# A change to a kernel

A Trainium2 kernel in raw Bass. Each change is traced through the code before it is run; then its result is given, and at the end why.

## The inputs

From the reference program:

~~~python
kernel_name = 'mk_metaformer_d1_conv_nchw256_r4_a75307'
~~~

The reference program's inputs, by name, type and shape:

~~~text
x: float32 [32, 64, 56, 56]
L0_conv_weight: float32 [64, 64, 3, 3]
L0_conv_gamma: float32 [64]
L0_conv_beta: float32 [64]
L0_ffn_Wr: float32 [64, 8]
L0_ffn_br: float32 [8]
L0_ffn_W1: float32 [8, 64, 64]
L0_ffn_b1: float32 [8, 64]
L0_ffn_g1: float32 [8, 64]
L0_ffn_be1: float32 [8, 64]
L0_ffn_m1: float32 [8, 64]
L0_ffn_v1: float32 [8, 64]
L0_ffn_W2: float32 [8, 64, 64]
L0_ffn_b2: float32 [8, 64]
L0_ffn_g2: float32 [8, 64]
L0_ffn_be2: float32 [8, 64]
L0_ffn_m2: float32 [8, 64]
L0_ffn_v2: float32 [8, 64]
L0_ffn_Wo: float32 [8, 64, 64]
L0_ffn_bo: float32 [8, 64]
~~~

## The kernel

This version passes the check below. Parts that the changes do not touch are left out, as marked.

~~~python
from contextlib import ExitStack
import concourse.bass as bass
from concourse import mybir
F32 = mybir.dt.float32
F32R = mybir.dt.float32r
F16 = mybir.dt.float16
BF16 = mybir.dt.bfloat16
I32 = mybir.dt.int32
ALU = mybir.AluOpType
ACT = mybir.ActivationFunctionType
AX = mybir.AxisListType
P = 128
B, C, H, W = 32, 64, 56, 56
E = 8
PAIRS = E // 2
RP = H // 2
KERNEL = 3
TAPS = KERNEL * KERNEL
GA = 4
KG = RP // GA
NA = KG * W
TWOS = B // 2
XRING = 2
SRING = 2
TILES = ((0, 0), (1, 1), (0, 1), (1, 0))
STEPS = 2
G = 4
BG = B // G
NG = BG * W
QUADS = E // 4
UNITS = G * QUADS
POINTS = 6
LN_EPS, BN1_EPS, BNF_EPS = 1e-5, 1e-5, 1e-3
EXP_MASK = 0x7F800000
SQRT2 = 2.0 ** 0.5
class Schedule:
    def __init__(self, t, x1, centre, power, var, root, square, inv, logits, gate, turn, wb):
        self.t, self.x1, self.centre, self.power = t, x1, centre, power
        self.var, self.root, self.square, self.inv = var, root, square, inv
        self.logits, self.gate, self.turn, self.wb = logits, gate, turn, wb
def metaformer_kernel(nc, x, cw, gamma, beta, Wr, br, W1, b1, g1, be1, m1, v1, W2, b2, g2, be2, m2, v2, Wo, bo, out):
    with ExitStack() as ctx:
        def sb(name, shape, dt, to=ctx):
            return to.enter_context(nc.sbuf_tensor(name, shape, dt))
        def sem(name):
            return ctx.enter_context(nc.semaphore(name))
# ... lines 47 to 51 left out
        to_half = sb("to_half", [C, 2, C], F32)
# ... lines 53 to 62 left out
        wr = sb("wr", [P, E], F32)
# ... lines 64 to 68 left out
        wT = sb("wT", [C, W], F32)
        bn = sb("bn", [P, 31], F32)
        SCALE, OFFSET, SW, OFFSET1 = bn[:, 0:1], bn[:, 1:2], bn[:, 2:3], bn[:, 16:17]
        OLD_MEAN, OLD, NEW, MEANS, MEAN, MINUS_MEAN = bn[:, 17:18], bn[:, 18:20], bn[:, 20:22], bn[:, 22:23], bn[:, 12:13], bn[:, 30:31]
# ... lines 73 to 94 left out
        t = sb("t", [P, G, NG], F32)
        xc = sb("xc", [P, 2, STEPS, 2, NG], F32)
        spread = sb("spread", [P, STEPS, 2, NG], F32)
        rs = sb("rs", [P, NG], F32)
        sq = sb("sq", [P, NG], F32)
        vareps = sb("vareps", [P, NG], F32)
        upper = sb("upper", [P, NG], F32)
        xin = sb("xin", [P, 2, B, W], F32)
        placed = sb("placed", [C, PAIRS * 2, W], F32)
        feat2 = sb("feat2", [P, 2, NG], F32)
        feat = sb("feat", [P, 2, W], F32)
        gate = sb("gate", [W, 2, E], F32)
        gate_e = sb("gate_e", [W, 2, E], F32)
        gate_s = sb("gate_s", [W, 2, 2], F32)
        wb = sb("wb", [P, 2, PAIRS, 2, W], F32)
        gconst = sb("gconst", [P, 2, W], F32)
        rs_rows = nc.dram_tensor("rs_rows", [2, 2, STEPS, 2, NG], F32).ap()
        ps = ctx.enter_context(nc.psum_tensor("ps", [P, 8, 512], F32))
        L1_BANKS, L2_BANKS, ACC_BANKS, FIRST_BANKS = 0, (2, 4), 6, (4, 0)
        s_cw = sem("s_cw")
        s_ffn = sem("s_ffn")
        s_w2 = sem("s_w2")
        s_const = sem("s_const")
        s_zero = sem("s_zero")
        s_dve = sem("s_dve")
        f_pool = sem("f_pool")
        f_act = sem("f_act")
        f_dve = sem("f_dve")
        s_act = sem("s_act")
        s_pe = sem("s_pe")
# ... lines 125 to 133 left out
        s_bn = sem("s_bn")
        x_loaded = [sem(f"x_loaded{p}") for p in range(STEPS)]
        t_done = sem("t_done")
        x1_done = sem("x1_done")
        centre_done = sem("centre_done")
        xc_kept = sem("xc_kept")
        xc_done = sem("xc_done")
        var_done = sem("var_done")
        var_read = sem("var_read")
        root_steps = sem("root_steps")
        root_done = sem("root_done")
        rs_done = sem("rs_done")
        d_rs = sem("d_rs")
        rs_kept = sem("rs_kept")
        first_spread = sem("first_spread")
        rb_loaded = [sem(f"rb_loaded{p}") for p in range(STEPS)]
        u_done = [sem(f"u_done{p}") for p in range(STEPS)]
        feat_done = sem("feat_done")
        logits_done = sem("logits_done")
        gate_sub = sem("gate_sub")
        gate_exp = sem("gate_exp")
        gate_done = sem("gate_done")
        logits_read = sem("logits_read")
        wT_full = sem("wT_full")
        wT_done = sem("wT_done")
        placed_done = sem("placed_done")
        wb_full = sem("wb_full")
        wb_done = sem("wb_done")
        g_full = sem("g_full")
        g_done = sem("g_done")
# ... lines 164 to 168 left out
        z2_full = [sem(f"z2_full{i}") for i in range(2)]
        v_done = [sem(f"v_done{i}") for i in range(2)]
        centre_free = sem("centre_free")
        logits_free = sem("logits_free")
# ... lines 173 to 182 left out
        RING2 = 2
        A_BANKS, CONV_BANKS = (0, 2), (4, 6)
        N_CW, N_W2, N_FFN = 4, 3, 29
        def xa_slot(m):
            return m % XRING
        N_XA = 64
        LATE = 2
        NEW_SHARE = LATE / TWOS
        FOLD_VAR = 3
        FOLD_ALL = 34
        HALVES = POINTS * UNITS
        STEADY = Schedule(
            t=(12, 15, 18, 21), x1=(20, 24, 26, 32), centre=(31, 43), power=(33, 45),
            var=52, root=54, square=57, inv=(60, 62), logits=87, gate=90, turn=93, wb=95)
        AHEAD = Schedule(
            t=(0, 0, 0, 0), x1=(0, 0, 0, 0), centre=(), power=(),
            var=3, root=3, square=3, inv=(3, 3), logits=5, gate=6, turn=7, wb=8)
        def places_at(when, h):
            return [g for g in range(len(when)) if when[g] == h]
        def body_of_chunks(chunk):
            for k in range(RP):
                chunk(k, k % 2, k == 0, min(RP - 1 - k, 2))
        def prep_point(prep, k, s, left, half):
            if left:
                prep(STEADY, k + 1, 1 - s, half + HALVES)
            if left > 1:
                prep(STEADY, k + 2, s, half)
        with nc.Block() as block:
            @block.sync
            def _(sp):
                for s in stored:
                    sp.sem_inc(s, 16)
                for h in range(2):
                    sp.dma_start(cwt[64 * h:64 * h + 64], cw).then_inc(s_cw, 16)
                    sp.dma_start(gb[64 * h:64 * h + 64, 0:1], gamma.rearrange("(c o) -> c o", o=1)).then_inc(s_cw, 16)
                def load_images(m):
                    if m >= XRING:
                        sp.wait_ge(a_centred, GA * (m - XRING) + GA)
                    for n in range(2):
                        for h in range(2):
                            xb = x[2 * m + (n ^ h), :, RP * h:RP * h + RP, :].rearrange("c k w -> c (k w)")
                            sp.dma_start(xa[64 * h:64 * h + 64, xa_slot(m), n].rearrange("p g e -> p (g e)"), xb).then_inc(s_xa[xa_slot(m)], 16)
                for m in range(TWOS):
                    load_images(m)
                def load_half(q, s, p):
                    images = slice(2 * BG * p, 2 * BG * p + 2 * BG)
                    for h in range(2):
                        sp.dma_start(xin[64 * h:64 * h + 64, s, images], x[images, :, RP * h + q, :].rearrange("b c w -> c b w")).then_inc(x_loaded[p], 16)
                sp.wait_ge(a_stats, 1)
                for q in range(2):
                    for p in range(STEPS):
                        if q:
                            sp.wait_ge(x_loaded[p], 32)
                        load_half(q, q, p)
                def spread_rs(q, s):
                    sp.wait_ge(rs_done, q + 1)
                    for i in range(2 * STEPS):
                        sp.dma_start(rs_rows[s, :, i // 2, i % 2], rs[32 * i:32 * i + 2, :]).then_inc(rs_kept, 16)
                    sp.wait_ge(rs_kept, 32 * STEPS * q)
                    for p in range(STEPS):
                        for h in range(2):
                            sp.dma_start(spread[64 * h:64 * h + 64, p],
                                         rs_rows[s, h, p:p + 1].broadcast_to([C, 2, NG])).then_inc(rb_loaded[p], 16)
                def store(k, g):
                    images = slice(BG * g, BG * g + BG)
                    sp.wait_ge(sum_done, G * k + g + 1)
                    for h in range(2):
                        sp.dma_start(out[images, :, RP * h + k, :].rearrange("b c w -> c b w"),
                                     o[64 * h:64 * h + 64, images]).then_inc(stored[g], 16)
                def chunk(k, s, first, left):
                    if left > 1:
                        sp.wait_ge(x1g_done, G * k + 2)
                        load_half(k + 2, s, 0)
                    if not first:
                        store(k - 1, G - 1)
                    if left > 1:
                        sp.wait_ge(x1g_done, G * k + G)
                        load_half(k + 2, s, 1)
                    if left:
                        spread_rs(k + 1, 1 - s)
                    for g in range(G - 1):
                        store(k, g)
                    if not left:
                        store(k, G - 1)
                body_of_chunks(chunk)
                for s in stored:
                    sp.wait_ge(s, 32 * RP + 16)
            @block.gpsimd
            def _(pool):
                for s, n in (*((u, 1) for u in u_done), (feat_done, 1)):
                    pool.sem_inc(s, n)
                nc.gpsimd.memset(ident[:], 0.0).then_inc(s_const, 1)
                nc.gpsimd.memset(halves[:], 0.0).then_inc(s_const, 1)
                nc.gpsimd.memset(ones64[:], 0.0)
# ... lines 277 to 292 left out
                for i, vec in enumerate((g1, v1, g2, v2)):
                    dma(rows[:, i, :], vec.rearrange("(o e) h -> o (e h)", o=1).broadcast_to([P, E * C])).then_inc(s_ffn, 16)
                for i, vec in enumerate((g1, v1, b1, m1, be1)):
                    dma(cols[:, i, 0, :], vec.rearrange("(q two) h -> (two h) q", two=2), allow_slow_non_contiguous=True).then_inc(s_ffn, 16)
                for i, vec in enumerate((g2, v2, b2, m2, be2)):
                    for hi in range(2):
                        dma(cols[64 * hi:64 * hi + 64, i, 1, :], vec.rearrange("(t n) h -> t h n", t=2)[hi], allow_slow_non_contiguous=True).then_inc(s_ffn, 16)
                for hi in range(2):
                    dma(wraw[64 * hi:64 * hi + 64], W1.rearrange("e d h -> d e h")).then_inc(s_ffn, 16)
                    dma(wo[64 * hi:64 * hi + 64], Wo.rearrange("(t n) h c -> t h n c", t=2)[hi]).then_inc(s_ffn, 16)
                dma(gb[0:64, 1:2], beta.rearrange("(c o) -> c o", o=1)).then_inc(s_ffn, 16)
                dma(gb[64:128, 1:2], beta.rearrange("(c o) -> c o", o=1)).then_inc(s_ffn, 16)
                for hi in range(2):
                    dma(brb[:, hi, :], br.rearrange("(o e) -> o e", o=1).broadcast_to([W, E])).then_inc(s_ffn, 16)
                dma(w2raw[:], W2.rearrange("(q two) h k -> (two h) q k", two=2)).then_inc(s_w2, 16)
                pool.wait_ge(s_zero, 2)
                for hi in range(2):
                    dma(wr[64 * hi:64 * hi + 64, :], Wr).then_inc(s_ffn, 16)
                    dma(expert_const[E * hi:E * hi + E, 64 * hi:64 * hi + 64], bo).then_inc(s_w2, 16)
                T = nc.gpsimd
                count = [0]
                def step(ins):
                    count[0] += 1
                    ins.then_inc(f_pool, 1)
                    pool.wait_ge(f_pool, count[0])
                def inverse_root(var, first):
                    step(T.tensor_tensor(var, var, first, ALU.mult))
                    step(T.tensor_tensor(var, var, first, ALU.mult))
                    step(T.tensor_scalar(var, var, -0.5, 1.5, ALU.mult, ALU.add))
                    step(T.tensor_tensor(first, first, var, ALU.mult))
                def row(i):
                    return rows[:, i, :]
                def col(i):
                    return cols[:, i].rearrange("p a q -> p (a q)")
# ... lines 327 to 355 left out
                def norm(q, s, p):
                    pool.wait_ge(rb_loaded[p], 32 * q)
                    nc.gpsimd.tensor_tensor(xc[:, s, p], xc[:, s, p], spread[:, p], ALU.mult).then_inc(u_done[p], 1)
                FEAT_STEPS = 3
                def feature(q, s):
                    for p in range(STEPS):
                        pool.wait_ge(u_done[p], q + 2)
                    pool.wait_ge(logits_done, q + 1)
                    nc.gpsimd.tensor_tensor(feat2[:], xc[:, s, 0], xc[:, s, 1], ALU.add).then_inc(p_feat, 1)
                    for n, half in enumerate((NG // 2, NG // 4)):
                        pool.wait_ge(p_feat, FEAT_STEPS * q - FEAT_STEPS + n + 1)
                        nc.gpsimd.tensor_tensor(feat2[:, :, 0:half], feat2[:, :, 0:half], feat2[:, :, half:2 * half], ALU.add).then_inc(p_feat, 1)
                    pool.wait_ge(p_feat, FEAT_STEPS * q)
                    nc.gpsimd.tensor_tensor(feat[:], feat2[:, :, 0:W], feat2[:, :, W:2 * W], ALU.add).then_inc(feat_done, 1)
                def add_const(k, s, g):
                    if g == 0:
                        pool.wait_ge(g_done, k + 1)
                    pool.wait_ge(stored[g], 32 * k + 16)
                    images = slice(BG * g, BG * g + BG)
                    nc.gpsimd.tensor_tensor(o[:, images, :], xin[:, s, images, :], gconst[:, s:s + 1, :].broadcast_to([P, BG, W]),
                                            ALU.add).then_inc(x1g_done, 1)
                def add_upper(k, g):
                    pool.wait_ge(upper_done, G * k + g + 2)
                    pool.wait_ge(out_done, G * k + g + 2)
                    og = o[:, BG * g:BG * g + BG, :].rearrange("p b w -> p (b w)")
                    nc.gpsimd.tensor_tensor(og, og, upper[:], ALU.add).then_inc(sum_done, 1)
                def chunk(k, s, first, left):
                    for g in range(G - 1):
                        add_const(k, s, g)
                    if not first:
                        add_upper(k - 1, G - 1)
                    add_const(k, s, G - 1)
                    add_upper(k, 0)
                    if left:
                        for p in range(STEPS):
                            norm(k + 1, 1 - s, p)
                        feature(k + 1, 1 - s)
                    add_upper(k, 1)
                    add_upper(k, 2)
                    if not left:
                        add_upper(k, G - 1)
                body_of_chunks(chunk)
            @block.tensor
            def _(pe):
# ... lines 400 to 407 left out
                last.then_inc(s_pe, 1)
                def centre_images(m, turn, slot, g):
                    if g == 0:
                        pe.wait_ge(s_xa[slot], N_XA * turn + N_XA)
                    pe.wait_ge(a_signed, GA * m + g + 1)
                    pe.sem_inc(a_free, 1)
                    for low, high in TILES:
                        rows_ = slice(64 * low, 64 * low + 64)
                        last = mm(ps[64 * high:64 * high + 64, A_BANKS[g % 2] + low, 0:NA], centre64[rows_, :],
                                  xa[rows_, slot, low ^ high, g, :], start=True, stop=True)
                    last.then_inc(a_centred, 1)
# ... lines 419 to 445 left out
                pe.wait_ge(a_stats, TWOS + 1)
                mm(ps[:, 0, 0:1], halves[:], MEANS, start=True, stop=True).then_inc(s_pe, 1)
                pe.wait_ge(a_stats, TWOS + 2)
                mm(ps[:, 0, 1:2], halves_old[:], SQUARES[:, 0:1], start=True, stop=False)
                mm(ps[:, 0, 1:2], halves_new[:], SQUARES[:, 1:2], start=False, stop=True).then_inc(s_pe, 1)
                def layer1(k, s, u, i):
                    unit, g, q = UNITS * k + u, u // QUADS, u % QUADS + QUADS * i
                    pe.wait_ge(u_done[g // 2], k + 2)
                    if i:
                        pe.wait_ge(h_done[0], unit + 1)
                    elif not (isinstance(k, int) and k == 0 and u == 0):
                        pe.wait_ge(h_done[1], unit)
                    pe.sem_inc(l1_free, 1)
                    for two in range(2):
                        for ab in range(2):
                            half = slice(64 * ab, 64 * ab + 64)
                            last = mm(ps[64 * two:64 * two + 64, L1_BANKS + ab, 0:NG], w1[half, P * q + C * two:P * q + C * two + C],
                                      xc[half, s, g // 2, ab ^ (g % 2), :], start=True, stop=True)
                    last.then_inc(z1_full[i], 1)
                def layer2(k, u, ab, first, left):
                    unit, Q = UNITS * k + u, u % QUADS
                    if ab == 0:
                        for i in range(2):
                            pe.wait_ge(h_done[i], unit + 1)
                    pe.wait_ge(v_done[ab], unit + 1)
                    if ab == 0 and u == 0:
                        pe.wait_ge(g_done, k + 1)
                    if ab == 0 and u == 1 and left:
                        pe.wait_ge(var_read, k + 2)
                    if ab == 0 and u == UNITS - 1 and left:
                        pe.wait_ge(logits_read, k + 2)
                    if ab == 1 and left > 1 and u in (5, 7):
                        pe.wait_ge(xc_kept, STEPS * k + 2 * STEPS + (1 if u == 5 else 2))
                    pe.sem_inc(l2_free, 1)
                    for low, i in ((0, 0), (1, 1), (0, 1), (1, 0)):
                        rows_ = slice(64 * low, 64 * low + 64)
                        last = mm(ps[64 * i:64 * i + 64, L2_BANKS[ab] + low, 0:NG], w2[rows_, Q + QUADS * i, :],
                                  h[rows_, u % 2, i, ab, :], start=True, stop=True)
                    last.then_inc(z2_full[ab], 1)
                def layer3(k, u, d):
                    unit, g, Q = UNITS * k + u, u // QUADS, u % QUADS
                    if d == 0:
                        for ab in range(2):
                            pe.wait_ge(v_done[ab], unit + 2)
                        if Q == 0:
                            pe.wait_ge(out_done, G * k + g + 1)
                            pe.wait_ge(upper_done, G * k + g + 1)
                        pe.sem_inc(l3_free, 1)
                    for low, par in ((0, 0), (1, 1), (0, 1), (1, 0)):
                        rows_ = slice(64 * low, 64 * low + 64)
                        last = mm(ps[64 * par:64 * par + 64, ACC_BANKS + low, 0:NG], wo[rows_, 2 * Q + d, :],
                                  v[rows_, u % 2, par ^ (g % 2), d, :], start=(Q == 0 and d == 0), stop=(Q == QUADS - 1 and d == 1))
                    if d:
                        last.then_inc(l3_done, 1)
                def prep(at, q, s, h):
                    Y, Z = L2_BANKS
                    for p in places_at(at.centre, h):
                        pe.wait_ge(x1_done, G * q + 2 * p + 2 + G)
                        if q == 1 and p == 0:
                            for n in range(STEPS):
                                pe.wait_ge(u_done[n], 2)
                        elif q == 1:
                            pe.wait_ge(xc_kept, STEPS + 1)
                        else:
                            pe.wait_ge(v_done[1], UNITS * (q - 2) + (5, 7)[p] + 1)
                        pe.sem_inc(centre_free, 1)
                        for low, high in ((0, 0), (1, 1), (0, 1), (1, 0)):
                            rows_ = slice(64 * low, 64 * low + 64)
                            g = 2 * p + (low ^ high)
                            last = mm(ps[64 * high:64 * high + 64, Z + low, 0:NG], centre64[rows_, :],
                                      xin[rows_, s, BG * g:BG * g + BG, :], start=True, stop=True)
                        last.then_inc(centre_done, 1)
                    if h == at.var:
                        pe.wait_ge(xc_done, STEPS * q + STEPS)
                        if at is STEADY:
                            pe.wait_ge(v_done[0], UNITS * (q - 1) + 2)
                        for i in range(2 * STEPS):
                            last = mm(ps[32 * i:32 * i + 32, Y, 0:NG], var_ones[:], spread[:, i // 2, i % 2, :], start=True, stop=True)
                        last.then_inc(var_done, 1)
                    if h == at.logits:
                        pe.wait_ge(feat_done, q + 2)
                        if at is STEADY:
                            pe.wait_ge(v_done[0], UNITS * (q - 1) + UNITS - 2 + 2)
                        pe.sem_inc(logits_free, 1)
                        for par in range(2):
                            for low in range(2):
                                rows_ = slice(64 * low, 64 * low + 64)
                                last = mm(ps[0:W, Y + low, E * par:E * par + E], feat[rows_, par, :], wr[rows_, :], start=True, stop=True)
                        last.then_inc(logits_done, 1)
                    if h == at.turn:
                        pe.wait_ge(gate_done, q + 1)
                        if at is STEADY:
                            pe.wait_ge(v_done[0], UNITS * (q - 1) + UNITS - 1 + 2)
                        pe.sem_inc(turn_free, 1)
                        mm(ps[0:C, Y, 0:W], gate_w[:], ident[0:C, 0:W], start=True, stop=True).then_inc(wT_full, 1)
                    if h == at.wb:
                        pe.wait_ge(placed_done, q + 1)
                        pe.wait_ge(wT_done, q + 1)
                        pe.sem_inc(wb_free, 1)
                        for hi in range(2):
                            last = mm(ps[64 * hi:64 * hi + 64, Y + 1, 0:NG], to_half[:, hi, :], placed[:].rearrange("p a w -> p (a w)"),
                                      start=True, stop=True)
                        last.then_inc(wb_full, 1)
                        for par in range(2):
                            last = mm(ps[64 * par:64 * par + 64, Y, 0:W], expert_const[:, 64 * par:64 * par + 64], wT[:], start=True, stop=True)
                        last.then_inc(g_full, 1)
                def chunk(k, s, first, left):
                    for u in range(UNITS):
                        following = (k, s, u + 1) if u + 1 < UNITS else (k + 1, 1 - s, 0)
                        before = (k, u - 1) if u else (k - 1, UNITS - 1)
                        some_follows = left or u + 1 < UNITS
                        some_before = u or not first
                        if some_follows:
                            layer1(*following, 0)
                        prep_point(prep, k, s, left, POINTS * u)
                        layer2(k, u, 0, first, left)
                        prep_point(prep, k, s, left, POINTS * u + 1)
                        if some_before:
                            layer3(*before, 0)
                        prep_point(prep, k, s, left, POINTS * u + 2)
                        if some_follows:
                            layer1(*following, 1)
                        prep_point(prep, k, s, left, POINTS * u + 3)
                        layer2(k, u, 1, first, left)
                        prep_point(prep, k, s, left, POINTS * u + 4)
                        if some_before:
                            layer3(*before, 1)
                        prep_point(prep, k, s, left, POINTS * u + 5)
                    if not left:
                        for d in range(2):
                            layer3(k, UNITS - 1, d)
                def first_centre(p):
                    pe.wait_ge(x1_done, 2 * p + 2 + G)
                    for low, high in TILES:
                        rows_ = slice(64 * low, 64 * low + 64)
                        g = 2 * p + (low ^ high)
                        last = mm(ps[64 * high:64 * high + 64, FIRST_BANKS[p] + low, 0:NG], centre64[rows_, :],
                                  xin[rows_, 0, BG * g:BG * g + BG, :], start=True, stop=True)
                    last.then_inc(centre_done, 1)
                def first_deviations():
                    pe.wait_ge(rs_done, 1)
                    pe.wait_ge(xc_kept, 1)
                    for xy in range(2):
                        for p, high in TILES:
                            rows_ = slice(64 * p, 64 * p + 64)
                            last = mm(ps[64 * high:64 * high + 64, L2_BANKS[xy] + p, 0:NG], pick[rows_, xy, high, :], rs[rows_, :],
                                      start=True, stop=True)
                    last.then_inc(first_spread, 1)
# ... lines 594 to 612 left out
            def _(act):
                for s, n in ((a_signed, 2), (a_kept, 2), (upper_done, 1)):
                    act.sem_inc(s, n)
                A = nc.scalar.activation
# ... lines 617 to 621 left out
                A(convw[:, 0:8].rearrange("p t c -> p (t c)"), ps[:, CONV_BANKS[1], :], ACT.Copy)
                A(convw[:, 8], ps[:, CONV_BANKS[1] + 1, 0:C], ACT.Copy).then_inc(s_act, 1)
                def sign_images(m, g):
                    if g == 0 and m >= SRING:
                        act.wait_ge(a_conv, GA * (m - SRING) + GA)
                    act.wait_ge(a_centred, GA * m + g + 1)
                    rows_ = sgn[:, m % SRING, 1:H + 1, 1:W + 1].rearrange("p (two k) w -> p two k w", two=2)
                    A(rows_[:, :, KG * g:KG * g + KG, :], ps[:, A_BANKS[g % 2]:A_BANKS[g % 2] + 2, 0:NA].rearrange("p a (k w) -> p a k w", w=W),
                      ACT.Sign).then_inc(a_signed, 1)
                def keep_images(m, g):
                    act.wait_ge(a_conv, GA * m + g + 1)
                    A(y[:, KG * g:KG * g + KG, 2 * m:2 * m + 2, :].rearrange("p k b w -> p b k w"),
                      ps[:, CONV_BANKS[g % 2]:CONV_BANKS[g % 2] + 2, 0:NA].rearrange("p b (k w) -> p b k w", w=W), ACT.Copy).then_inc(a_kept, 1)
                def fold_roots():
                    act.wait_ge(f_pool, FOLD_VAR)
                    count = 0
                    for var, first in ((rows[:, 1, :], tmp[:, 0, :]), (cols[:, 1], cols[:, 5]), (rows[:, 3, :], tmp[:, 1, :])):
                        A(first, var, ACT.Ln).then_inc(f_act, 1)
                        act.wait_ge(f_act, count + 1)
                        A(first, first, ACT.Exp, scale=-0.5).then_inc(f_act, 1)
                        count += 2
# ... lines 643 to 656 left out
                def layer1_out(k, u, i):
                    unit, q = UNITS * k + u, u % QUADS + QUADS * i
                    act.wait_ge(z1_full[i], unit + 1)
                    if not (isinstance(k, int) and k == 0 and u == 0):
                        act.wait_ge(z2_full[1], unit)
                    A(h[:, u % 2, i], ps[:, L1_BANKS:L1_BANKS + 2, 0:NG], ACT.Relu, bias=bias[:, 0, q:q + 1]).then_inc(h_done[i], 1)
                def take_upper(k, g):
                    act.wait_ge(l3_done, UNITS * k + QUADS * g + QUADS + RING2)
                    if not (isinstance(k, int) and k == 0 and g == 0):
                        act.wait_ge(sum_done, G * k + g)
                    A(upper[:], ps[:, ACC_BANKS + 1, 0:NG], ACT.Copy).then_inc(upper_done, 1)
                def prep(at, q, s, h):
                    Y, Z = L2_BANKS
                    if h == at.gate:
                        act.wait_ge(gate_sub, q + 1)
                        A(gate_e[:], gate[:], ACT.Exp).then_inc(gate_exp, 1)
                    for p in places_at(at.centre, h):
                        act.wait_ge(centre_done, STEPS * q + p + 1)
                        A(xc[:, s, p], ps[:, Z:Z + 2, 0:NG], ACT.Copy).then_inc(xc_kept, 1)
                    for p in places_at(at.power, h):
                        act.wait_ge(xc_kept, STEPS * q + p + 1)
                        act.wait_ge(u_done[p], q + 1)
                        A(spread[:, p], xc[:, s, p], ACT.Square).then_inc(xc_done, 1)
                    for g in places_at(at.t, h):
                        act.wait_ge(x1_done, G * q + g + 1)
                        yq = y[:, q, BG * g:BG * g + BG, :] if isinstance(q, int) else \
                            y[:, bass.ds(q, 1), BG * g:BG * g + BG, :].rearrange("p o b w -> p (o b) w")
                        A(t[:, g].rearrange("p (b w) -> p b w", w=W), yq, ACT.Relu, bias=OFFSET1, scale=SCALE).then_inc(t_done, 1)
                    if h == at.var:
                        act.wait_ge(var_done, q + 1)
                        A(rs[:], ps[:, Y, 0:NG], ACT.Ln, bias=LN_EPS).then_inc(root_steps, 1)
                        A(vareps[:], ps[:, Y, 0:NG], ACT.Copy, bias=LN_EPS).then_inc(var_read, 1)
                    if h == at.root:
                        act.wait_ge(root_steps, 2 * q + 1)
                        A(rs[:], rs[:], ACT.Exp, scale=-0.5).then_inc(root_steps, 1)
                    if h == at.square:
                        act.wait_ge(root_steps, 2 * q + 2)
                        A(sq[:], rs[:], ACT.Square).then_inc(root_done, 1)
                    if h == at.turn:
                        act.wait_ge(wT_full, q + 1)
                        act.wait_ge(placed_done, q + 1)
                        A(wT[0:2 * E, :], ps[0:2 * E, Y, 0:W], ACT.Copy).then_inc(wT_done, 1)
                    if h == at.wb:
                        act.wait_ge(wb_full, q + 1)
                        A(wb[:, s].rearrange("p a b w -> p (a b w)"), ps[:, Y + 1, 0:NG], ACT.Copy).then_inc(wb_done, 1)
                        act.wait_ge(g_full, q + 1)
                        A(gconst[:, s, :], ps[:, Y, 0:W], ACT.Copy, bias=-1.0).then_inc(g_done, 1)
                def chunk(k, s, first, left):
                    for u in range(UNITS):
                        following = (k, u + 1) if u + 1 < UNITS else (k + 1, 0)
                        if u == 1 and not first:
                            take_upper(k - 1, G - 1)
                        elif u > 1 and u % QUADS == 1:
                            take_upper(k, u // QUADS - 1)
                        for i in range(2):
                            if left or u + 1 < UNITS:
                                layer1_out(*following, i)
                            for p in range(POINTS // 2):
                                prep_point(prep, k, s, left, POINTS * u + POINTS // 2 * i + p)
                    if not left:
                        take_upper(k, G - 1)
                act.wait_ge(s_bn, 1)
                prep(AHEAD, 0, 0, 0)
                for p in range(STEPS):
                    act.wait_ge(centre_done, p + 1)
                    bank = FIRST_BANKS[p]
                    A(spread[:, p], ps[:, bank:bank + 2, 0:NG], ACT.Square).then_inc(xc_done, 1)
                prep(AHEAD, 0, 0, AHEAD.var)
                for h_ in STEADY.t:
                    prep(STEADY, 1, 1, h_)
# ... lines 727 to 737 left out
            def _(dve):
                V = nc.vector
# ... lines 740 to 747 left out
                def step(ins):
                    count[0] += 1
                    ins.then_inc(s_dve, 1)
                    dve.wait_ge(s_dve, count[0])
# ... lines 752 to 775 left out
                def image_stats(m, g):
                    dve.wait_ge(a_kept, GA * m + g + 3)
                    for b in range(2 * m, 2 * m + 2):
                        last = V.bn_stats(stats[:, b, g, :], y[:, KG * g:KG * g + KG, b, :])
                    if g == GA - 1:
                        last.then_inc(a_stats, 1)
# ... lines 782 to 787 left out
                def old_stats():
                    dve.wait_ge(a_stats, TWOS - LATE)
                    step(V.bn_aggr(OLD, stats[:, 0:2 * (TWOS - LATE)].rearrange("p b g s -> p (b g s)")))
                    step(V.tensor_scalar(OLD_MEAN, OLD[:, 0:1], 1.0 - NEW_SHARE, None, ALU.mult))
                    dve.wait_ge(s_ffn, 16 * N_FFN)
                    step(V.tensor_scalar(SW2, SW, SW, None, ALU.mult))
                    step(V.tensor_scalar(SWG, SW, gb[:, 0:1], None, ALU.mult))
                    step(V.tensor_scalar(BETA1, gb[:, 1:2], 1.0, None, ALU.add))
# ... lines 796 to 808 left out
                                                  op0=ALU.mult, op1=ALU.add)
                last.then_inc(a_stats, 1)
                step(V.tensor_scalar(MINUS_MEAN, MEAN, -1.0, None, ALU.mult))
                dve.wait_ge(s_pe, 3)
                V.tensor_scalar(bn[:, 10:11], ps[:, 0, 1:2], SW2, BN1_EPS, ALU.mult, ALU.add).then_inc(a_stats, 1)
                dve.wait_ge(s_act, 4)
                step(V.reciprocal(bn[:, 15:16], bn[:, 11:12]))
                step(V.tensor_scalar(SCALE, bn[:, 15:16], SWG, None, ALU.mult))
                V.scalar_tensor_tensor(out=OFFSET1, in0=MINUS_MEAN, scalar=SCALE, in1=BETA1, op0=ALU.mult, op1=ALU.add).then_inc(s_bn, 1)
                def layer2_out(k, s, u, ab):
                    unit, g, Q = UNITS * k + u, u // QUADS, u % QUADS
                    if u == 0 and ab == 0:
                        dve.wait_ge(wb_done, k + 1)
                    dve.wait_ge(z2_full[ab], unit + 2)
                    if ab == 0:
                        dve.wait_ge(l3_done, unit + 1)
                    par = ab ^ (g % 2)
                    for d in range(2):
                        n = 2 * Q + d
                        last = V.scalar_tensor_tensor(out=v[:, u % 2, ab, d, :].rearrange("p (b w) -> p b w", w=W),
                                                      in0=ps[:, L2_BANKS[ab] + d, 0:NG].rearrange("p (b w) -> p b w", w=W), scalar=negb2[:, n:n + 1],
                                                      in1=wb[:, s, n, par:par + 1, :].broadcast_to([P, BG, W]),
                                                      op0=ALU.max, op1=ALU.mult)
                    last.then_inc(v_done[ab], 1)
                def add_out(k, g):
                    dve.wait_ge(l3_done, UNITS * k + QUADS * g + QUADS + RING2)
                    dve.wait_ge(x1g_done, G * k + g + 1)
                    og = o[:, BG * g:BG * g + BG, :].rearrange("p b w -> p (b w)")
                    V.tensor_tensor(og, ps[:, ACC_BANKS, 0:NG], og, ALU.add).then_inc(out_done, 1)
                GATE_STEPS, RS_STEPS = 4, 2
                def prep(at, q, s, h):
                    Y, Z = L2_BANKS
                    for g in places_at(at.x1, h):
                        if g % 2 == 0:
                            dve.wait_ge(x_loaded[g // 2], 32 * q + 32)
                        dve.wait_ge(t_done, G * q + g + 1)
                        xg = xin[:, s, BG * g:BG * g + BG, :]
                        V.scalar_tensor_tensor(out=xg, in0=t[:, g].rearrange("p (b w) -> p b w", w=W), scalar=2.0, in1=xg,
                                               op0=ALU.min, op1=ALU.add).then_inc(x1_done, 1)
                    if h == at.inv[0]:
                        dve.wait_ge(root_done, q + 1)
                        dve.wait_ge(var_read, q + 1)
                        V.tensor_tensor(sq[:], vareps[:], sq[:], ALU.mult).then_inc(d_rs, 1)
                    if h == at.inv[1]:
                        dve.wait_ge(d_rs, RS_STEPS * q + 1)
                        V.tensor_scalar(sq[:], sq[:], -0.5, 1.5, ALU.mult, ALU.add).then_inc(d_rs, 1)
                        dve.wait_ge(d_rs, RS_STEPS * q + 2)
                        V.tensor_tensor(rs[:], rs[:], sq[:], ALU.mult).then_inc(rs_done, 1)
                    if h == at.logits:
                        dve.wait_ge(logits_done, q + 2)
                        lower, higher = (ps[0:W, Y + i, 0:2 * E] for i in range(2))
                        flat = gate[:].rearrange("p a e -> p (a e)")
                        V.tensor_tensor(flat, lower, brb[:].rearrange("p a e -> p (a e)"), ALU.add).then_inc(d_gate, 1)
                        dve.wait_ge(d_gate, GATE_STEPS * q + 1)
                        V.tensor_tensor(flat, higher, flat, ALU.add).then_inc(logits_read, 1)
                    if h == at.gate:
                        dve.wait_ge(logits_read, q + 1)
                        V.tensor_reduce(gate_s[:, :, 0:1], gate[:], AX.X, ALU.max).then_inc(d_gate, 1)
                        dve.wait_ge(d_gate, GATE_STEPS * q + 2)
                        V.tensor_tensor(gate[:], gate[:], gate_s[:, :, 0:1].broadcast_to([W, 2, E]), ALU.subtract).then_inc(gate_sub, 1)
                        dve.wait_ge(gate_exp, q + 1)
                        V.tensor_reduce(gate_s[:, :, 0:1], gate_e[:], AX.X, ALU.add).then_inc(d_gate, 1)
                        dve.wait_ge(d_gate, GATE_STEPS * q + 3)
                        V.reciprocal(gate_s[:, :, 1:2], gate_s[:, :, 0:1]).then_inc(d_gate, 1)
                        dve.wait_ge(d_gate, GATE_STEPS * q + 4)
                        V.tensor_tensor(gate_w[0:W, 0:2 * E].rearrange("p (a e) -> p a e", a=2), gate_e[:],
                                        gate_s[:, :, 1:2].broadcast_to([W, 2, E]), ALU.mult).then_inc(gate_done, 1)
                    if h == at.turn:
                        dve.wait_ge(wT_full, q + 1)
                        V.tensor_tensor(placed[:], ps[0:C, Y:Y + 1, 0:W].broadcast_to([C, 2 * PAIRS, W]),
                                        own_place[:].rearrange("p n a -> p (n a)").rearrange("p (j o) -> p j o", o=1).broadcast_to([C, 2 * PAIRS, W]),
                                        ALU.mult).then_inc(placed_done, 1)
                def chunk(k, s, first, left):
                    for u in range(UNITS):
                        if u == 1 and not first:
                            add_out(k - 1, G - 1)
                        elif u > 1 and u % QUADS == 1:
                            add_out(k, u // QUADS - 1)
                        prep_point(prep, k, s, left, POINTS * u)
                        layer2_out(k, s, u, 0)
                        for p in range(1, POINTS - 1):
                            prep_point(prep, k, s, left, POINTS * u + p)
                        layer2_out(k, s, u, 1)
                    if not left:
                        add_out(k, G - 1)
                prep(AHEAD, 0, 0, 0)
                for p in range(STEPS):
                    dve.wait_ge(xc_done, p + 1)
                    bank = FIRST_BANKS[p]
                    V.tensor_copy(xc[:, 0, p], ps[:, bank:bank + 2, 0:NG]).then_inc(xc_kept, 1)
                prep(AHEAD, 0, 0, AHEAD.var)
                dve.wait_ge(first_spread, 1)
                dve.wait_ge(xc_kept, STEPS)
                Y, Z = L2_BANKS
                for p in range(STEPS):
# ... lines 904 to 907 left out
                for half in (NG // 2, NG // 4):
                    step(V.tensor_tensor(feat2[:, :, 0:half], feat2[:, :, 0:half], feat2[:, :, half:2 * half], ALU.add))
                V.tensor_tensor(feat[:], feat2[:, :, 0:W], feat2[:, :, W:2 * W], ALU.add).then_inc(feat_done, 1)
                prep(STEADY, 1, 1, STEADY.x1[0])
                prep(AHEAD, 0, 0, AHEAD.logits)
# ... lines 913 to 920 left out
_INS = ["x", "L0_conv_weight", "L0_conv_gamma", "L0_conv_beta", "L0_ffn_Wr", "L0_ffn_br", "L0_ffn_W1", "L0_ffn_b1",
        "L0_ffn_g1", "L0_ffn_be1", "L0_ffn_m1", "L0_ffn_v1", "L0_ffn_W2", "L0_ffn_b2", "L0_ffn_g2", "L0_ffn_be2",
        "L0_ffn_m2", "L0_ffn_v2", "L0_ffn_Wo", "L0_ffn_bo"]
def kernel(**inputs):
# ... lines 925 to 929 left out
    for name in _INS:
        a = _np.ascontiguousarray(inputs[name])
        arrays[f"in_{name}"] = a
        args.append(nc.dram_tensor(f"in_{name}", a.shape, mybir.dt.from_np(a.dtype), kind="ExternalInput").ap())
    args.append(nc.dram_tensor("out", (B, C, H, W), F32, kind="ExternalOutput").ap())
# ... lines 935 to 938 left out
~~~

## The check

Each version is built for the chip and then run in the instruction-level simulator with its race detector on. The run must end, and the outputs must be finite and agree with the reference within bounds. A version can fail by a data race, a semaphore race, a deadlock, NaN or inf, wrong values, a read of memory that it has not written, or a refusal by the build. The simulator fills memory that was never written with NaN and refuses most reads of bytes that still belong to an earlier tile.

## Change 1, to the kernel above

~~~diff
--- before.py
+++ after.py
@@ -109,6 +109,7 @@
         wb = sb("wb", [P, 2, PAIRS, 2, W], F32)
         gconst = sb("gconst", [P, 2, W], F32)
         rs_rows = nc.dram_tensor("rs_rows", [2, 2, STEPS, 2, NG], F32).ap()
+        gate_rows = nc.dram_tensor("gate_rows", [2, E, 2, W], F32).ap()
         ps = ctx.enter_context(nc.psum_tensor("ps", [P, 8, 512], F32))
         L1_BANKS, L2_BANKS, ACC_BANKS, FIRST_BANKS = 0, (2, 4), 6, (4, 0)
         s_cw = sem("s_cw")
@@ -145,6 +146,8 @@
         rs_done = sem("rs_done")
         d_rs = sem("d_rs")
         rs_kept = sem("rs_kept")
+        gates_kept = sem("gates_kept")
+        wb_loaded = sem("wb_loaded")
         first_spread = sem("first_spread")
         rb_loaded = [sem(f"rb_loaded{p}") for p in range(STEPS)]
         u_done = [sem(f"u_done{p}") for p in range(STEPS)]
@@ -192,8 +195,8 @@
         FOLD_ALL = 34
         HALVES = POINTS * UNITS
         STEADY = Schedule(
-            t=(12, 15, 18, 21), x1=(20, 24, 26, 32), centre=(31, 43), power=(33, 45),
-            var=52, root=54, square=57, inv=(60, 62), logits=87, gate=90, turn=93, wb=95)
+            t=(9, 15, 21, 27), x1=(16, 21, 36, 39), centre=(31, 43), power=(33, 45),
+            var=52, root=54, square=56, inv=(58, 60), logits=85, gate=86, turn=89, wb=94)
         AHEAD = Schedule(
             t=(0, 0, 0, 0), x1=(0, 0, 0, 0), centre=(), power=(),
             var=3, root=3, square=3, inv=(3, 3), logits=5, gate=6, turn=7, wb=8)
@@ -236,13 +239,21 @@
                         load_half(q, q, p)
                 def spread_rs(q, s):
                     sp.wait_ge(rs_done, q + 1)
-                    for i in range(2 * STEPS):
-                        sp.dma_start(rs_rows[s, :, i // 2, i % 2], rs[32 * i:32 * i + 2, :]).then_inc(rs_kept, 16)
-                    sp.wait_ge(rs_kept, 32 * STEPS * q)
+                    for h in range(2):
+                        sp.dma_start(rs_rows[s, h].rearrange("p i n -> (p i) n"), rs[h:h + 97:32, :]).then_inc(rs_kept, 16)
+                    sp.wait_ge(rs_kept, 32 * q)
                     for p in range(STEPS):
                         for h in range(2):
                             sp.dma_start(spread[64 * h:64 * h + 64, p],
                                          rs_rows[s, h, p:p + 1].broadcast_to([C, 2, NG])).then_inc(rb_loaded[p], 16)
+                def spread_gates(q, s):
+                    sp.wait_ge(wT_done, q + 1)
+                    for a in range(2):
+                        sp.dma_start(gate_rows[s, :, a], wT[E * a:E * a + E, :]).then_inc(gates_kept, 16)
+                    sp.wait_ge(gates_kept, 32 * q)
+                    for hi in range(2):
+                        sp.dma_start(wb[64 * hi:64 * hi + 64, s].rearrange("p n a w -> p (n a w)"),
+                                     gate_rows[s, PAIRS * hi:PAIRS * hi + PAIRS].rearrange("(o n) a w -> o (n a w)", o=1).broadcast_to([C, NG])).then_inc(wb_loaded, 16)
                 def store(k, g):
                     images = slice(BG * g, BG * g + BG)
                     sp.wait_ge(sum_done, G * k + g + 1)
@@ -255,13 +266,16 @@
                         load_half(k + 2, s, 0)
                     if not first:
                         store(k - 1, G - 1)
+                    if left:
+                        spread_rs(k + 1, 1 - s)
                     if left > 1:
                         sp.wait_ge(x1g_done, G * k + G)
                         load_half(k + 2, s, 1)
+                    for g in range(G - 2):
+                        store(k, g)
                     if left:
-                        spread_rs(k + 1, 1 - s)
-                    for g in range(G - 1):
-                        store(k, g)
+                        spread_gates(k + 1, 1 - s)
+                    store(k, G - 2)
                     if not left:
                         store(k, G - 1)
                 body_of_chunks(chunk)
@@ -472,8 +486,10 @@
                         pe.wait_ge(g_done, k + 1)
                     if ab == 0 and u == 1 and left:
                         pe.wait_ge(var_read, k + 2)
+                    if ab == 1 and u == UNITS - 2 and left:
+                        pe.wait_ge(logits_read, k + 2)
                     if ab == 0 and u == UNITS - 1 and left:
-                        pe.wait_ge(logits_read, k + 2)
+                        pe.wait_ge(wT_done, k + 2)
                     if ab == 1 and left > 1 and u in (5, 7):
                         pe.wait_ge(xc_kept, STEPS * k + 2 * STEPS + (1 if u == 5 else 2))
                     pe.sem_inc(l2_free, 1)
@@ -524,28 +540,34 @@
                         last.then_inc(var_done, 1)
                     if h == at.logits:
                         pe.wait_ge(feat_done, q + 2)
+                        bank = Y
                         if at is STEADY:
-                            pe.wait_ge(v_done[0], UNITS * (q - 1) + UNITS - 2 + 2)
+                            pe.wait_ge(v_done[1], UNITS * (q - 1) + UNITS - 3 + 2)
+                            bank = Z
                         pe.sem_inc(logits_free, 1)
                         for par in range(2):
                             for low in range(2):
                                 rows_ = slice(64 * low, 64 * low + 64)
-                                last = mm(ps[0:W, Y + low, E * par:E * par + E], feat[rows_, par, :], wr[rows_, :], start=True, stop=True)
+                                last = mm(ps[0:W, bank + low, E * par:E * par + E], feat[rows_, par, :], wr[rows_, :], start=True, stop=True)
                         last.then_inc(logits_done, 1)
                     if h == at.turn:
                         pe.wait_ge(gate_done, q + 1)
                         if at is STEADY:
-                            pe.wait_ge(v_done[0], UNITS * (q - 1) + UNITS - 1 + 2)
+                            pe.wait_ge(v_done[0], UNITS * (q - 1) + UNITS - 2 + 2)
                         pe.sem_inc(turn_free, 1)
                         mm(ps[0:C, Y, 0:W], gate_w[:], ident[0:C, 0:W], start=True, stop=True).then_inc(wT_full, 1)
                     if h == at.wb:
-                        pe.wait_ge(placed_done, q + 1)
                         pe.wait_ge(wT_done, q + 1)
+                        if at is STEADY:
+                            pe.wait_ge(v_done[0], UNITS * (q - 1) + UNITS - 1 + 2)
+                        else:
+                            pe.wait_ge(placed_done, q + 1)
                         pe.sem_inc(wb_free, 1)
-                        for hi in range(2):
-                            last = mm(ps[64 * hi:64 * hi + 64, Y + 1, 0:NG], to_half[:, hi, :], placed[:].rearrange("p a w -> p (a w)"),
-                                      start=True, stop=True)
-                        last.then_inc(wb_full, 1)
+                        if at is AHEAD:
+                            for hi in range(2):
+                                last = mm(ps[64 * hi:64 * hi + 64, Y + 1, 0:NG], to_half[:, hi, :], placed[:].rearrange("p a w -> p (a w)"),
+                                          start=True, stop=True)
+                            last.then_inc(wb_full, 1)
                         for par in range(2):
                             last = mm(ps[64 * par:64 * par + 64, Y, 0:W], expert_const[:, 64 * par:64 * par + 64], wT[:], start=True, stop=True)
                         last.then_inc(g_full, 1)
@@ -694,11 +716,13 @@
                         A(sq[:], rs[:], ACT.Square).then_inc(root_done, 1)
                     if h == at.turn:
                         act.wait_ge(wT_full, q + 1)
-                        act.wait_ge(placed_done, q + 1)
+                        if at is AHEAD:
+                            act.wait_ge(placed_done, q + 1)
                         A(wT[0:2 * E, :], ps[0:2 * E, Y, 0:W], ACT.Copy).then_inc(wT_done, 1)
                     if h == at.wb:
-                        act.wait_ge(wb_full, q + 1)
-                        A(wb[:, s].rearrange("p a b w -> p (a b w)"), ps[:, Y + 1, 0:NG], ACT.Copy).then_inc(wb_done, 1)
+                        if at is AHEAD:
+                            act.wait_ge(wb_full, 1)
+                            A(wb[:, s].rearrange("p a b w -> p (a b w)"), ps[:, Y + 1, 0:NG], ACT.Copy).then_inc(wb_done, 1)
                         act.wait_ge(g_full, q + 1)
                         A(gconst[:, s, :], ps[:, Y, 0:W], ACT.Copy, bias=-1.0).then_inc(g_done, 1)
                 def chunk(k, s, first, left):
@@ -818,7 +842,10 @@
                 def layer2_out(k, s, u, ab):
                     unit, g, Q = UNITS * k + u, u // QUADS, u % QUADS
                     if u == 0 and ab == 0:
-                        dve.wait_ge(wb_done, k + 1)
+                        if k == 0:
+                            dve.wait_ge(wb_done, 1)
+                        else:
+                            dve.wait_ge(wb_loaded, 32 * k)
                     dve.wait_ge(z2_full[ab], unit + 2)
                     if ab == 0:
                         dve.wait_ge(l3_done, unit + 1)
@@ -856,7 +883,8 @@
                         V.tensor_tensor(rs[:], rs[:], sq[:], ALU.mult).then_inc(rs_done, 1)
                     if h == at.logits:
                         dve.wait_ge(logits_done, q + 2)
-                        lower, higher = (ps[0:W, Y + i, 0:2 * E] for i in range(2))
+                        bank = Z if at is STEADY else Y
+                        lower, higher = (ps[0:W, bank + i, 0:2 * E] for i in range(2))
                         flat = gate[:].rearrange("p a e -> p (a e)")
                         V.tensor_tensor(flat, lower, brb[:].rearrange("p a e -> p (a e)"), ALU.add).then_inc(d_gate, 1)
                         dve.wait_ge(d_gate, GATE_STEPS * q + 1)
@@ -873,7 +901,7 @@
                         dve.wait_ge(d_gate, GATE_STEPS * q + 4)
                         V.tensor_tensor(gate_w[0:W, 0:2 * E].rearrange("p (a e) -> p a e", a=2), gate_e[:],
                                         gate_s[:, :, 1:2].broadcast_to([W, 2, E]), ALU.mult).then_inc(gate_done, 1)
-                    if h == at.turn:
+                    if h == at.turn and at is AHEAD:
                         dve.wait_ge(wT_full, q + 1)
                         V.tensor_tensor(placed[:], ps[0:C, Y:Y + 1, 0:W].broadcast_to([C, 2 * PAIRS, W]),
                                         own_place[:].rearrange("p n a -> p (n a)").rearrange("p (j o) -> p j o", o=1).broadcast_to([C, 2 * PAIRS, W]),
~~~

### Trace

1. Inventory.
 - DRAM scratch `gate_rows` [2, E, 2, W]; semaphores `gates_kept`, `wb_loaded`.
 - STEADY halves: t 9/15/21/27, x1 16/21/36/39, square 56, inv 58/60, logits 85, gate 86, turn 89, wb 94.
 - `spread_rs`: two DMAs of `rs[h:h+97:32]`, wait 32*q. New `spread_gates`: `wT` to DRAM to `wb`.
 - SP chunk order: rs before the second load, gates before `store(k, 2)`.
 - PE: `layer2` waits for `logits_read` (u=6, ab=1) and `wT_done` (u=7, ab=0); logits move to Z (banks 4, 5); turn and wb waits change; `to_half` matmuls only in AHEAD.
 - ACT: `placed_done`, `wb_full` and the `wb` copy only in AHEAD. DVE: `wb_loaded` wait, logits bank, `placed` only in AHEAD.

2. Are all new schedule points visited? HALVES = 6*8 = 48. PE and ACT visit residues 0 to 5. DVE visits 0 and `range(1, POINTS - 1)`, so residue 5 is skipped. DVE uses x1 residues 4, 3, 0, 3; inv 58 and 60 give 4 and 0; logits 85 gives 1; gate 86 gives 2. Turn 89 gives 5, but the DVE branch is now AHEAD only, so nothing is lost. The prologue calls with t or x1 values match no other field used on the same engine.

3. rs rows. For h=1 the slice is rows 1, 33, 65, 97, four rows. `rs_rows[s, h]` flattened has index 2p+i = i_old, and the old code put row 32*i+h there. The mapping is the same. The partition step is in dim 0, where the Trainium skill's DMA page says the partition is taken from. Count: 2 DMAs of 16 give 32 per q, q from 1: waits 32, 64, ..., 864. Exact.

4. Gate layout. `wT` row E*a+e goes to `gate_rows[s, e, a]`. Half hi reads experts 4*hi to 4*hi+3, flattened (n a w) = 4*2*56 = 448 = NG, into `wb[:, s, n, a, w]`. `wo` is loaded as "(t n) h c" with t=hi, and `layer2_out` indexes `wb[:, s, n, par]` with n=2Q+d. Expert 4*hi+n on half hi agrees. Values match the old path.

5. Who orders the round trip? SP waits for `wT_done` q+1, writes, waits for `gates_kept` 32*q, then loads; DVE waits for `wb_loaded` 32*k at chunk k. Chunk 0: `wb_done` 1 from AHEAD. Chunk 1: 32, after q=1. Chunk 27: 864. A later pair cannot fill the count: loads for k+1 follow `wT_done` k+2, behind `v_done[0]` of unit 6 in chunk k, behind DVE's passed wait. This is the full-count rule of the Trainium skill's DMA page.

6. Can ACT overwrite `wT` while the DMA reads it? `wT`(q+1) needs `wT_full`, which needs `v_done[0]` of unit 6 in chunk q, so DVE passed `wb_loaded` 32*q, whose loads were issued after `gates_kept` 32*q. Closed. The same chain protects `gate_rows[s]` two turns later and `wb[:, s]` against chunk q-2 readers, since DVE reached chunk q-1. The wT matmul reader for q precedes turn q+1 on PE.

7. Removed `wT_full` wait on DVE: does `gate_w` get overwritten under PE? The turn matmul of q-1 is followed by layer2 matmuls with `z2_full`, which DVE awaits before gate q; the TensorE page states that matmuls complete in program order. Closed.

8. Logits in Z. Half 37, u=6 position 1. PE waits for `v_done[1]` >= 8k+7; unit u yields u+2, so unit 5 is drained. Centre p=0 used Z at half 31, and `layer2(k,5,1)` waited for `xc_kept`. The next Z writer, `layer2(k,6,1)`, waits for `logits_read` k+2 = q+1, DVE's last read. Centre p=1 at half 43 waits for 8k+8, unit 6 drained. Row halves write banks 4 and 5 separately. DVE reads Z too in STEADY and Y in AHEAD, matching PE.

9. Y. Turn at half 41 waits for 8k+8, unit 6 ab 0 drained. `layer2(k,7,0)` waits for `wT_done` k+2, ACT's read. The wb point at half 46 waits for 8k+9, unit 7 ab 0 drained; `layer2(k+1,0,0)` waits for `g_done`. No two engines meet in bank 2 at the turn: `placed`, DVE's reader of the turn's output there, exists only in AHEAD, where ACT and PE keep `placed_done`.

10. Deadlock at unit 6? DVE half 37 needs PE half 37, which needs `feat_done` from the pool. The pool needs `add_upper(k,0)` (ACT and DVE at u=3) and `rb_loaded`. SP reaches `spread_rs` after `store(k-1,3)`, whose `add_upper(k-1,3)` precedes on the pool. DVE gives `rs_done` at half 12. Then ACT half 38 lies after `layer1_out(k,7,0)`, whose `layer1` PE issued at the start of u=6. ACT half 41 lies after `layer1_out(k,7,1)`, issued before PE half 39. So `gate_exp`, `gate_done`, `wT_full` and `wT_done` all arrive before PE needs them.

11. Does SP reordering starve anyone? The second load waits for `x1g_done` 4k+4; `add_const(k,3)` needs `store(k-1,3)`, already issued. Its consumer is x1 g=2 at DVE half 36, past half 12. While SP sits at `spread_gates`, it withholds only `store(k,2)`, needed by `add_const(k+1,2)`; the next load needs only the first two constants. Left=1 still issues both spreads; left=0 stores g=0 to 3 and both are skipped.

12. x1 and t. x1 g at 16/21/36/39 follows t at 9/15/21/27. ACT half 9 waits for x1(k+1, g), finished in chunk k-1. Centres at 31 and 43 follow x1 21 and 39. `xin` slots are reloaded only after `x1g_done`. inv 58 (half 10) follows ACT square at half 8, which needs only unit 0 of layer2 and `root_steps`. Closed. The PE prologue and the rest of DVE's prologue are left out; the printed calls stay consistent.

13. Weighing: no fault found. The riskiest access is the DMA read of `wT` and write of `wb`, now outside the engines' order; `dve.wait_ge(wb_loaded, 32 * k)` with the `v_done[0]` wait before turn closes it. A residual doubt is the strided partition slice and the hidden prologue. The forecast is a pass.

Verdict before the run: it passes the check (chance of passing: 87 in 100).

### Result

The version passed the check. It also gave the right result on a Trainium2 chip.

## Why change 1 passed

A near version deadlocked:

~~~text
DeadlockException: Deadlock detected!
simulate(): machine quiescent with 6 timeline(s) still parked — deadlock:
  The program has branches, so an instruction said to be still to come may never run.
  Core 0: ACT is stuck at I-13438 (Activation, kernel.py:705): placed_done (Sem149) is 1 and must be >= 2. Everything found on this core that adds to it has run; DVE I-16273 (TensorTensor, kernel.py:886) is the last in program order.
[cut]
~~~

From that version to this one (the hunks that bear on the fault; 4 others are left out):

~~~diff
--- before.py
+++ after.py
@@ -244,4 +247,12 @@
                             sp.dma_start(spread[64 * h:64 * h + 64, p],
                                          rs_rows[s, h, p:p + 1].broadcast_to([C, 2, NG])).then_inc(rb_loaded[p], 16)
+                def spread_gates(q, s):
+                    sp.wait_ge(wT_done, q + 1)
+                    for a in range(2):
+                        sp.dma_start(gate_rows[s, :, a], wT[E * a:E * a + E, :]).then_inc(gates_kept, 16)
+                    sp.wait_ge(gates_kept, 32 * q)
+                    for hi in range(2):
+                        sp.dma_start(wb[64 * hi:64 * hi + 64, s].rearrange("p n a w -> p (n a w)"),
+                                     gate_rows[s, PAIRS * hi:PAIRS * hi + PAIRS].rearrange("(o n) a w -> o (n a w)", o=1).broadcast_to([C, NG])).then_inc(wb_loaded, 16)
                 def store(k, g):
                     images = slice(BG * g, BG * g + BG)
@@ -477,5 +491,4 @@
                     if ab == 0 and u == UNITS - 1 and left:
                         pe.wait_ge(wT_done, k + 2)
-                        pe.wait_ge(placed_done, k + 2)
                     if ab == 1 and left > 1 and u in (5, 7):
                         pe.wait_ge(xc_kept, STEPS * k + 2 * STEPS + (1 if u == 5 else 2))
@@ -545,13 +558,15 @@
                         mm(ps[0:C, Y, 0:W], gate_w[:], ident[0:C, 0:W], start=True, stop=True).then_inc(wT_full, 1)
                     if h == at.wb:
-                        pe.wait_ge(placed_done, q + 1)
                         pe.wait_ge(wT_done, q + 1)
                         if at is STEADY:
                             pe.wait_ge(v_done[0], UNITS * (q - 1) + UNITS - 1 + 2)
+                        else:
+                            pe.wait_ge(placed_done, q + 1)
                         pe.sem_inc(wb_free, 1)
-                        for hi in range(2):
-                            last = mm(ps[64 * hi:64 * hi + 64, Y + 1, 0:NG], to_half[:, hi, :], placed[:].rearrange("p a w -> p (a w)"),
-                                      start=True, stop=True)
-                        last.then_inc(wb_full, 1)
+                        if at is AHEAD:
+                            for hi in range(2):
+                                last = mm(ps[64 * hi:64 * hi + 64, Y + 1, 0:NG], to_half[:, hi, :], placed[:].rearrange("p a w -> p (a w)"),
+                                          start=True, stop=True)
+                            last.then_inc(wb_full, 1)
                         for par in range(2):
                             last = mm(ps[64 * par:64 * par + 64, Y, 0:W], expert_const[:, 64 * par:64 * par + 64], wT[:], start=True, stop=True)
@@ -702,9 +717,11 @@
                     if h == at.turn:
                         act.wait_ge(wT_full, q + 1)
-                        act.wait_ge(placed_done, q + 1)
+                        if at is AHEAD:
+                            act.wait_ge(placed_done, q + 1)
                         A(wT[0:2 * E, :], ps[0:2 * E, Y, 0:W], ACT.Copy).then_inc(wT_done, 1)
                     if h == at.wb:
-                        act.wait_ge(wb_full, q + 1)
-                        A(wb[:, s].rearrange("p a b w -> p (a b w)"), ps[:, Y + 1, 0:NG], ACT.Copy).then_inc(wb_done, 1)
+                        if at is AHEAD:
+                            act.wait_ge(wb_full, 1)
+                            A(wb[:, s].rearrange("p a b w -> p (a b w)"), ps[:, Y + 1, 0:NG], ACT.Copy).then_inc(wb_done, 1)
                         act.wait_ge(g_full, q + 1)
                         A(gconst[:, s, :], ps[:, Y, 0:W], ACT.Copy, bias=-1.0).then_inc(g_done, 1)
@@ -826,5 +843,8 @@
                     unit, g, Q = UNITS * k + u, u // QUADS, u % QUADS
                     if u == 0 and ab == 0:
-                        dve.wait_ge(wb_done, k + 1)
+                        if k == 0:
+                            dve.wait_ge(wb_done, 1)
+                        else:
+                            dve.wait_ge(wb_loaded, 32 * k)
                     dve.wait_ge(z2_full[ab], unit + 2)
                     if ab == 0:
@@ -882,5 +902,5 @@
                         V.tensor_tensor(gate_w[0:W, 0:2 * E].rearrange("p (a e) -> p a e", a=2), gate_e[:],
                                         gate_s[:, :, 1:2].broadcast_to([W, 2, E]), ALU.mult).then_inc(gate_done, 1)
-                    if h == at.turn:
+                    if h == at.turn and at is AHEAD:
                         dve.wait_ge(wT_full, q + 1)
                         V.tensor_tensor(placed[:], ps[0:C, Y:Y + 1, 0:W].broadcast_to([C, 2 * PAIRS, W]),
~~~

The easiest place to break was the new `turn=89`. It falls at half 89 − 48 = 41 = 6·6 + 5. DVE's `chunk` visits residue 0 and `range(1, POINTS - 1)`, so never 5. PE and ACT visit it.

The near version had the same `turn=89` but kept DVE's `placed` work under `if h == at.turn:`. Only the AHEAD call ran, which leaves `placed_done` at 1. ACT's `act.wait_ge(placed_done, q + 1)` at q = 1 then needs 2. The message gives exactly these values, and says that everything found that adds to the semaphore has run.

In this version `if h == at.turn and at is AHEAD` makes the skip harmless, because ACT's wait is AHEAD only, PE's steady waits on `placed_done` are gone, and steady `wb` arrives by `spread_gates` under `dve.wait_ge(wb_loaded, 32 * k)`. The original kernel used `turn=93`, half 45, residue 3, which DVE visits.

The deciding rule comes from the code: every engine that must act at a schedule point has to visit it. The message confirms the count. The DMA page's full-count rule covers the new path.

The trace in hindsight. Step 2 decided it: "residue 5 is skipped" and the DVE turn branch is AHEAD only.

Step 11, "it withholds only `store(k,2)`", is false: SP runs in order, so the next chunk's load, `store(k, G - 1)` and `spread_rs` are held too.

Step 12, "needs only unit 0 of layer2 and `root_steps`", is false: ACT first passes `take_upper(k - 1, G - 1)`, with `l3_done` 8k+2 and `sum_done` 4k−1, and `layer1_out`, with `z1_full[0]` 8k+3. Neither closes a cycle.

Step 12 infers the initial `x1_done` offset, and it and step 2 lean on a partly omitted prologue. The simulator pass settles those for the checker, and the right result on the chip covers the strided `rs` slice there.

To carry over. When a schedule constant moves in a kernel whose engines walk the same points separately, reduce it to each engine's loop and check that every engine with work or an increment at that point visits it; where one does not, check that no wait still counts on it.
